# A change to a kernel

A Trainium2 kernel in raw Bass. Each change is traced through the code before it is run; then its result is given, and at the end why.

## The inputs

From the reference program:

~~~python
kernel_name = 'mk_adaln_d1_jaxref_r4_969ac7'
_drawn_inputs = setup_inputs
def setup_inputs(seed: int=0):
    np.random.seed(seed)
    _w = jnp.asarray
    def _L0_attn_setup():
        import jax, jax.numpy as jnp
        import numpy as np
        HIDDEN = 512
        NUM_HEADS = 16
        HEAD_DIM = HIDDEN // NUM_HEADS
        RANK = 64
        BATCH = 1
        SEQ = 512
        key = jax.random.key(seed)
        k1, k2, k3, k4, k5 = jax.random.split(key, 5)
        s_in = 0.02
        return {'hidden_states': jax.random.normal(k1, (BATCH, SEQ, HIDDEN), jnp.float32), 'Wq': jax.random.normal(k2, (RANK, HIDDEN), jnp.float32) * s_in, 'Wk': jax.random.normal(k3, (RANK, HIDDEN), jnp.float32) * s_in, 'Wv': jax.random.normal(k4, (HIDDEN, HIDDEN), jnp.float32) * s_in, 'Wo': jax.random.normal(k5, (HIDDEN, HIDDEN), jnp.float32) * s_in}
    _L0_attn_in = _L0_attn_setup()
    def _L0_ffn_setup():
        import math
        import jax, jax.numpy as jnp
        import numpy as np
        DIM = 512
        RANK = 8
        B, T = (4, 1024)
        def _orthogonal(key, n):
            a = jax.random.normal(key, (n, n), dtype=jnp.float32)
            q, r = jnp.linalg.qr(a)
            q = q * jnp.sign(jnp.diagonal(r))[None, :]
            return q
        key = jax.random.key(seed)
        kx, kf = jax.random.split(key)
        x = jax.random.normal(kx, (B, T, DIM), dtype=jnp.float32)
        fkeys = jax.random.split(kf, RANK)
        factors = jnp.stack([_orthogonal(fkeys[r], DIM) * (r + 1) ** (-0.5) for r in range(RANK)])
        bias = jnp.zeros((DIM,), dtype=jnp.float32)
        return {'x': x, 'factors': factors, 'bias': bias}
    _L0_ffn_in = _L0_ffn_setup()
    _L0_c = _w((lambda *s: np.random.randn(*s).astype(np.float32) * 0.05)(4, 512))
    _L0_wmod = _w((lambda *s: np.random.randn(*s).astype(np.float32) * 0.05)(512, 6 * 512) * 512 ** (-0.5))
    _d = {'L0_attn_hidden_states': _L0_attn_in['hidden_states'], 'L0_attn_Wq': _L0_attn_in['Wq'], 'L0_attn_Wk': _L0_attn_in['Wk'], 'L0_attn_Wv': _L0_attn_in['Wv'], 'L0_attn_Wo': _L0_attn_in['Wo'], 'L0_ffn_factors': _L0_ffn_in['factors'], 'L0_ffn_bias': _L0_ffn_in['bias'], 'L0_c': _L0_c, 'L0_wmod': _L0_wmod}
    _x0 = _d['L0_attn_hidden_states']
    _d['L0_attn_hidden_states'] = jax.random.normal(jax.random.fold_in(jax.random.key(seed), 1), (4, 1024, 512), dtype=_x0.dtype)
    del _x0
    return _d
def setup_inputs(seed=0):
    import zlib
    import numpy as np
    out = dict(_drawn_inputs(seed))
    spreads = {'L0_ffn_bias': (0.0, 0.877)}
    factors = {'L0_attn_Wq': 7.96, 'L0_attn_Wk': 7.449, 'L0_attn_Wv': 7.243, 'L0_attn_Wo': 7.234}
    for name, (base, spread) in spreads.items():
        noise = np.random.default_rng([zlib.crc32(name.encode()), seed]).standard_normal(out[name].shape)
        drawn = base * np.exp(spread * noise) if base else spread * noise
        out[name] = jnp.asarray(drawn.astype(out[name].dtype))
    for name, factor in factors.items():
        out[name] = (out[name] * factor).astype(out[name].dtype)
    return out
~~~

## The kernel

This version passes the check below. Parts that the changes do not touch are left out, as marked.

~~~python
from contextlib import ExitStack
import concourse.bass as bass
from concourse import mybir
F32 = mybir.dt.float32
F32R = mybir.dt.float32r
ACT = mybir.ActivationFunctionType
ALU = mybir.AluOpType
AX_X = mybir.AxisListType.X
P = 128
EPS = 1e-5
GATE_STEPS = 4
GATE_FLOOR = 0.25
SA, CA, GA, SB, CB, GB = range(6)
def adaln_block(nc, x, wqk_t, wv, wo_t, factors, bias, c_t, wmod, out):
    tokens, D = x.shape
    B = c_t.shape[1] // (D // P)
    C = D // P
    TB = tokens // B // P
    T = tokens // P
    PAIRS, PB = T // 2, TB // 2
    KEYS = TB * P
    R = wqk_t.shape[1] // 2
    NF = factors.shape[0]
    HALF = TB // 2
    NS = 3
    FSCALE = 1.0 / float(NF) ** 0.5
    assert (P, D, R, C, TB, B) == (128, 512, 64, 4, 8, 4) and KEYS == 2 * D
    x_pairs = x.rearrange("(g u p) d -> g p u d", u=2, p=P)
    out_pairs = out.rearrange("(g u p) d -> g p u d", u=2, p=P)
    gate_rows = nc.dram_tensor("gate_rows", [2, B, D], F32, kind="Internal").ap()
    with ExitStack() as ctx:
        def sb(name, shape, dt=F32, stack=ctx):
            return stack.enter_context(nc.sbuf_tensor(name, shape, dt))
        def bank(name, columns=D):
            return ctx.enter_context(nc.psum_tensor(name, [P, columns], F32))
        def sem(name):
            return ctx.enter_context(nc.semaphore(name))
        ident = sb("ident", [P, P])
        c_sb = sb("c_sb", [P, C, B])
        silu_den = sb("silu_den", [P, C, B])
        silu_c = sb("silu_c", [P, C, B])
        mod_t = sb("mod_t", [P, B, 4, C])
# ... lines 43 to 56 left out
        bias_bc = sb("bias_bc", [P, D])
        wvo_hi = sb("wvo_hi", [P, C, D], F32R)
        wvo_lo = sb("wvo_lo", [P, C, D], F32R)
        wqk_hi = sb("wqk_hi", [P, C, 2 * R], F32R)
# ... lines 61 to 66 left out
        qk_lo = sb("qk_lo", [P, PB, 2 * P], F32R)
        k_both = sb("k_both", [P, 2 * PB, 2 * P], F32R)
        gates = sb("gates", [P, 2, B, D])
        mod_rows = gates[0:B].rearrange("b a c d -> b (a c) d")
        with ExitStack() as setup:
            sb("under_x", [P, 2 * TB, D], F32, setup)
            sb("under_v_hi", [P, TB, D], F32, setup)
# ... lines 74 to 77 left out
            wqk_raw = sb("wqk_raw", [P, C, 2 * R], F32, setup)
# ... lines 79 to 82 left out
            f_stage = sb("f_stage", [P, NS, 2, D], F32, setup)
            sb("under_sum", [P, TB + C, D], F32, setup)
            f_sum = sb("f_sum", [P, C, D], F32, setup)
        wmod_sb = [wmod_0, wmod_1, wmod_2]
# ... lines 87 to 102 left out
        ps_s = bank("ps_s", KEYS)
        ps_t = [bank("ps_t0"), bank("ps_t1")]
        ps_v = bank("ps_v")
        ps_o = bank("ps_o")
        ps_y = bank("ps_y")
        ps_qk = bank("ps_qk")
        mod_banks = [ps_s[:, 0:D], ps_s[:, D:], ps_o[:], ps_y[:], ps_o[:], ps_y[:]]
        row_of = [0, 1, 2, 4, 5, 6]
        wvo_banks = [ps_v, ps_o, ps_y, ps_qk]
        c_loaded, wqk_loaded, bias_loaded, f0_loaded = (
            sem(n) for n in ("c_loaded", "wqk_loaded", "bias_loaded", "f0_loaded"))
        wmod_loaded = [[sem(f"wmod_loaded{i}_{k}") for k in range(C)] for i in range(3)]
        wv_loaded = [sem(f"wv_loaded{k}") for k in range(C)]
        wo_loaded = [sem(f"wo_loaded{k}") for k in range(C)]
        stage_loaded = [sem(f"stage_loaded{i}") for i in range(NS)]
# ... lines 118 to 120 left out
        gate_stored = [sem("ga_stored"), sem("gb_stored")]
        gate_loaded = [sem("ga_loaded"), sem("gb_loaded")]
        consts_set = sem("consts_set")
        ident_set = sem("ident_set")
        silu_exp, silu_steps = sem("silu_exp"), sem("silu_steps")
        mod_acc = sem("mod_acc")
        rows_done = sem("rows_done")
        mod_tps = sem("mod_tps")
        mod_t_done = sem("mod_t_done")
        wvo_acc, wvo_hi_done, wvo_lo_done = sem("wvo_acc"), sem("wvo_hi_done"), sem("wvo_lo_done")
        wqk_hi_done, wqk_lo_done = sem("wqk_hi_done"), sem("wqk_lo_done")
        f_added, f_hi_done, f_lo_done = sem("f_added"), sem("f_hi_done"), sem("f_lo_done")
        sp_passed, dve_passed, pool_passed = sem("sp_passed"), sem("dve_passed"), sem("pool_passed")
# ... lines 134 to 150 left out
        def wait(eng, semaphore, value):
            if not isinstance(value, int) or value > 0:
                eng.wait_ge(semaphore, value)
        def wait_alone(eng, passed, semaphore, value):
            eng.wait_ge(semaphore, value)
            eng.sem_inc(passed, 1)
        def batch_of(pair):
            return (pair >> 2) & (B - 1)
        def full(ap):
            return ap.bitcast(F32)
        block = ctx.enter_context(nc.Block())
        @block.sync
        def _(sp):
            def load_x(pair):
                if not isinstance(pair, int) or pair > 0:
                    wait_alone(sp, sp_passed, x_loaded, pair * 16)
                slot = (pair & (2 * PB - 1)) * 2
                sp.dma_start(x_ring[:, bass.ds(slot, 2), :], x_pairs[pair]).then_inc(x_loaded, 16)
            def store_pair(pair):
                wait_alone(sp, sp_passed, y_done, 2 * pair + 2)
                if not isinstance(pair, int) or pair > 0:
                    wait_alone(sp, sp_passed, y_stored, pair * 16)
                slot = (pair & (2 * PB - 1)) * 2
                sp.dma_start(out_pairs[pair], x_ring[:, bass.ds(slot, 2), :]).then_inc(y_stored, 16)
            def load_rows(to, source, k, loaded):
                sp.dma_start(to[:, k, :], source[P * k:P * (k + 1), :]).then_inc(loaded[k], 16)
            def load_wmod(i):
                for k in range(C):
                    load_rows(wmod_sb[i], wmod[:, 2 * D * i:2 * D * (i + 1)], k, wmod_loaded[i])
            def spread_gate(i, vector):
                sp.dma_start(gate_rows[i], mod_rows[:, row_of[vector], :]).then_inc(gate_stored[i], 16)
                sp.wait_ge(gate_stored[i], 16)
                sp.dma_start(gates[:, i].rearrange("p b d -> p (b d)"), gate_rows[i].rearrange(
                    "b d -> (b d)").partition_broadcast(P)).then_inc(gate_loaded[i], 16)
            sp.dma_start(c_sb[:].rearrange("p c b -> p (c b)"), c_t).then_inc(c_loaded, 16)
            load_wmod(0)
            load_x(0)
            sp.dma_start(wqk_raw[:], wqk_t.rearrange("(c p) n -> p c n", p=P)).then_inc(wqk_loaded, 16)
            for k in range(C):
                load_rows(wv_raw, wv, k, wv_loaded)
                load_rows(wo_raw, wo_t, k, wo_loaded)
            load_x(1)
            load_wmod(1)
            load_x(2)
            load_x(3)
            load_wmod(2)
            sp.dma_start(bias_bc[:], bias.partition_broadcast(P)).then_inc(bias_loaded, 16)
            load_x(4)
            load_x(5)
            sp.wait_ge(mod_acc, SB + 1)
            sp.dma_start(f_sum[:], factors[0].rearrange("(c p) n -> p c n", p=P)).then_inc(f0_loaded, 16)
            for i in range(2 * (NF - 1)):
                if i == NS:
                    sp.wait_ge(rows_done, 2 + GATE_STEPS)
                    sp.wait_ge(mod_tps, 1)
                    spread_gate(0, GA)
                wait(sp, f_added, i - NS + 1)
                src = factors[1 + i // 2].rearrange("(h c p) n -> h p c n", h=2, p=P)[i % 2]
                sp.dma_start(f_stage[:, i % NS], src).then_inc(stage_loaded[i % NS], 16)
            load_x(6)
            load_x(7)
            sp.wait_ge(rows_done, 4 + 2 * GATE_STEPS)
            sp.wait_ge(mod_tps, 2)
            spread_gate(1, GB)
            def turn_over(pair):
                store_pair(pair)
                wait_alone(sp, sp_passed, y_stored, pair * 16 + 16)
                load_x(pair + 2 * PB)
            turn_over(0)
# ... lines 220 to 230 left out
        def _(pe):
            def three(acc, a, b, first, last):
                (a_hi, a_lo), (b_hi, b_lo) = a, b
                nc.tensor.matmul(acc, a_hi, b_lo, start=first, stop=False)
                nc.tensor.matmul(acc, a_lo, b_hi, start=False, stop=False)
                return nc.tensor.matmul(acc, a_hi, b_hi, start=False, stop=last)
            def transposes(acc, source, n, base=0):
                for i in range(n):
                    last = nc.tensor.transpose(acc[:, P * i:P * (i + 1)],
                                               source[:, P * (base + i):P * (base + i + 1)], ident[:])
                return last
            def modulation(v):
                for k in range(C):
                    pe.wait_ge(wmod_loaded[v // 2][k], 16)
                    last = nc.tensor.matmul(mod_banks[v][0:B, :], silu_c[:, k, :],
                                            wmod_sb[v // 2][:, k, D * (v % 2):D * (v % 2 + 1)],
                                            start=(k == 0), stop=(k == C - 1))
                last.then_inc(mod_acc, 1)
            def modulation_columns(vectors):
                for i, v in enumerate(vectors):
                    for k in range(C):
                        at = (i * C + k) * B
                        last = nc.tensor.transpose(ps_t[0][:, at:at + B], mod_rows[:, row_of[v], P * k:P * (k + 1)],
                                                   ident[0:B, 0:B])
                last.then_inc(mod_tps, 1)
            def transpose_x(q):
                pe.wait_ge(xn_done, q + 1)
                wait(pe, h_f_done, q)
                transposes(ps_t[1], xn, C).then_inc(xt_ps, 1)
            def project_values(q, u):
                pe.wait_ge(h_lo_done, q + 1)
                wait(pe, v_lo_done, q)
                for k in range(C):
                    h = [part[:, k, P * u:P * (u + 1)] for part in (h_hi, h_lo)]
                    last = three(ps_v[:], h, (wvo_hi[:, k, :], wvo_lo[:, k, :]), k == 0, k == C - 1)
                last.then_inc(v_acc, 1)
            def project_qk(pair):
                wait(pe, qk_lo_done, pair)
                for k in range(C):
                    last = three(ps_qk[:, 0:2 * P], (wqk_hi[:, k, :], wqk_lo[:, k, :]),
                                 (h_hi[:, k, :], h_lo[:, k, :]), k == 0, k == C - 1)
                last.then_inc(qk_acc, 1)
            def scores(t, u, pair):
                pe.wait_ge(qs_hi_done, pair + 1)
                pe.wait_ge(qs_lo_done, pair + 1)
                pe.wait_ge(k_hi_done, (pair >> 2) * PB + PB)
                pe.wait_ge(k_lo_done, (pair >> 2) * PB + PB)
                wait(pe, exp_done, t)
                first = ((pair >> 2) & 1) * PB
                for n in range(2):
                    keys = k_both[:, bass.ds(first + 2 * n, 2), :]
                    acc = ps_s[:, D * n:D * (n + 1)]
                    nc.tensor.matmul(acc, qs_lo[:, P * u:P * (u + 1)], keys, start=True, stop=False)
                    last = nc.tensor.matmul(acc, qs_hi[:, P * u:P * (u + 1)], keys, start=False, stop=True)
                last.then_inc(s_acc, 1)
# ... lines 286 to 297 left out
            def attend(t, g, between=None):
# ... lines 299 to 301 left out
                for j in range(TB):
# ... lines 303 to 307 left out
                    last = three(ps_o[:], (pt_hi[:, j, :], pt_lo[:, j, :]), v, j == 0, j == TB - 1)
                last.then_inc(o_acc, 1)
            def feed_forward(t):
                pe.wait_ge(h2_lo_done, t + 1)
                wait(pe, ffn_done, t)
                for k in range(C):
                    last = three(ps_y[:], (h2_hi[:, k, :], h2_lo[:, k, :]),
                                 (f_hi[:, k, :], f_lo[:, k, :]), k == 0, k == C - 1)
                last.then_inc(y_acc, 1)
            def prep_pair(pair):
                for u in range(2):
                    if u:
                        pe.wait_ge(h_lo_done, 2 * pair + 2)
                        project_qk(pair)
                    transpose_x(2 * pair + u + 1)
                    project_values(2 * pair + u, u)
            def step(g, u, prep=True, next_x=True, following=True, older=2):
                t = 2 * g + u
                transpose_probs(t, prep)
                if older == 2:
# ... lines 328 to 335 left out
                if next_x:
                    pe.wait_ge(pt_lo_done, 2 * t + 2)
                    transpose_x(t + TB + 1)
                attend(t, g, t - 1 if older else None)
            pe.wait_ge(silu_steps, 3)
            modulation(SA)
            modulation(CA)
            pe.wait_ge(ident_set, 2)
            transpose_x(0)
            pe.wait_ge(rows_done, 2)
            modulation_columns((SA, CA))
            for k in range(C):
                pe.wait_ge(wv_loaded[k], 16)
                pe.wait_ge(wo_loaded[k], 16)
                for m in range(C):
                    last = nc.tensor.matmul(wvo_banks[m][:], wv_raw[:, k, P * m:P * (m + 1)], wo_raw[:, k, :],
                                            start=(k == 0), stop=(k == C - 1))
                    if k == C - 1:
                        last.then_inc(wvo_acc, 1)
            pe.wait_ge(wqk_lo_done, 1)
            pe.wait_ge(wvo_lo_done, C)
            prep_pair(0)
            modulation(GA)
            modulation(SB)
            with pe.Fori(1, PB) as pair:
                prep_pair(pair)
            scores(0, 0, 0)
            pe.wait_ge(rows_done, 3 + GATE_STEPS)
            modulation(CB)
            modulation(GB)
            pe.wait_ge(mod_t_done, 2)
            pe.wait_ge(rows_done, 4 + GATE_STEPS)
            modulation_columns((SB, CB))
            pe.wait_ge(mod_t_done, 4)
            pe.wait_ge(rows_done, 4 + 2 * GATE_STEPS)
            step(0, 0, older=0)
            step(0, 1, older=1)
            pe.wait_ge(f_hi_done, C)
            pe.wait_ge(f_lo_done, C)
            with pe.Fori(1, PAIRS - PB - 1) as g:
                for u in range(2):
                    step(g, u)
# ... lines 378 to 389 left out
        def _(act):
            def rounded(to, source):
                return nc.scalar.activation(to, source, ACT.Identity)
# ... lines 393 to 397 left out
            def normalize_x(q, u):
                act.wait_ge(nmr1_done, q + 1)
                wait(act, xt_ps, q)
                nc.scalar.activation(xn[:], x_ring[:, q & (2 * TB - 1), :], ACT.Identity,
                                     scale=rstd1[:, u:u + 1], bias=nmr1[:, u:u + 1]).then_inc(xn_done, 1)
            def modulate_x(q, b):
                act.wait_ge(xt_ps, q + 1)
                wait(act, h_lo_done, q)
                modulate(h_f, ps_t[1], b, 0).then_inc(h_f_done, 1)
            def values(q):
                act.wait_ge(v_acc, q + 1)
                rounded(v_hi[:, q & (2 * TB - 1), :], ps_v[:]).then_inc(v_hi_done, 1)
            def qk(pair):
                act.wait_ge(qk_acc, pair + 1)
                rounded(qk_hi[:, pair & (PB - 1), :], ps_qk[:, 0:2 * P]).then_inc(qk_hi_done, 1)
                rounded(k_both[0:R, pair & (2 * PB - 1), :], ps_qk[R:2 * R, 0:2 * P]).then_inc(k_hi_done, 1)
            def pair_q(pair):
                act.wait_ge(qk_hi_done, pair + 1)
                wait(act, s_acc, 2 * pair)
                source = full(qk_hi[0:R, pair & (PB - 1), :])
                rounded(qs_hi[0:R, :], source)
                rounded(qs_hi[R:2 * R, :], source).then_inc(qs_hi_done, 1)
            def exponentials(t, u):
                act.wait_ge(max_done, t + 1)
                nc.scalar.activation(probs[:], ps_s[:], ACT.Exp, bias=negmax[:, u:u + 1],
                                     accum_out=rowsum[:, u:u + 1]).then_inc(exp_done, 1)
# ... lines 424 to 453 left out
                    modulate_x1(t - 1, batch_of(g - 1 + u))
                if next_norm:
                    normalize_x(t + TB + 2, u)
            def prep_pair(pair):
                for u in range(2):
                    q = 2 * pair + u
                    if u:
                        qk(pair)
                    modulate_x(q + 1, batch_of(pair + u))
                    normalize_x(q + 2, u)
                    values(q)
            act.wait_ge(c_loaded, 16)
            nc.scalar.activation(silu_den[:], c_sb[:], ACT.Exp, scale=-1.0).then_inc(silu_exp, 1)
            normalize_x(0, 0)
            act.wait_ge(wqk_loaded, 16)
            rounded(wqk_hi[:], wqk_raw[:]).then_inc(wqk_hi_done, 1)
            act.wait_ge(mod_t_done, 2)
            modulate_x(0, 0)
            normalize_x(1, 1)
            for m in range(C):
                act.wait_ge(wvo_acc, m + 1)
                rounded(wvo_hi[:, m, :], wvo_banks[m][:]).then_inc(wvo_hi_done, 1)
            prep_pair(0)
            with act.Fori(1, PB) as pair:
                prep_pair(pair)
            pair_q(0)
            exponentials(0, 0)
            step(0, 0, older=0)
            act.wait_ge(f_added, 2 * (NF - 1))
            for k in range(C):
                rounded(f_hi[:, k, :], f_sum[:, k, :]).then_inc(f_hi_done, 1)
            act.wait_ge(mod_t_done, 4)
            step(0, 1, older=1)
            with act.Fori(1, PAIRS - PB - 1) as g:
                for u in range(2):
                    step(g, u)
# ... lines 490 to 499 left out
        def _(dve):
            def rest(to, whole, hi):
                return nc.vector.tensor_tensor(to, whole, full(hi), ALU.subtract)
            def x_stats(q, u):
                nc.vector.bn_stats(stats1[:, u, :], x_ring[:, q & (2 * TB - 1), :]).then_inc(stats1_done, 1)
                wait_alone(dve, dve_passed, stats1_done, q + 1)
                nc.vector.bn_aggr(mv1[:, u, :], stats1[:, u, :]).then_inc(mv1_done, 1)
            def h_parts(q, pair, u):
                dve.wait_ge(h_f_done, q + 1)
                wait(dve, qk_acc, pair)
                here = slice(P * u, P * (u + 1))
                nc.vector.tensor_copy(h_hi[:, :, here], h_f[:]).then_inc(h_hi_done, 1)
                dve.wait_ge(h_hi_done, q + 1)
                rest(h_lo[:, :, here], h_f[:], h_hi[:, :, here]).then_inc(h_lo_done, 1)
            def values(q):
                dve.wait_ge(v_hi_done, q + 1)
                slot = q & (2 * TB - 1)
                rest(v_lo[:, slot, :], ps_v[:], v_hi[:, slot, :]).then_inc(v_lo_done, 1)
            def qk(pair):
                dve.wait_ge(qk_hi_done, pair + 1)
                slot = pair & (PB - 1)
                dve.wait_ge(k_hi_done, pair + 1)
                rest(qk_lo[:, slot, :], ps_qk[:, 0:2 * P], qk_hi[:, slot, :]).then_inc(qk_lo_done, 1)
                dve.wait_ge(qk_lo_done, pair + 1)
                nc.vector.tensor_copy(k_both[R:2 * R, pair & (2 * PB - 1), :],
                                      full(qk_lo[R:2 * R, slot, :])).then_inc(k_lo_done, 1)
            def pair_q(pair):
                dve.wait_ge(qk_lo_done, pair + 1)
                wait(dve, s_acc, 2 * pair)
                source = full(qk_lo[0:R, pair & (PB - 1), :])
                nc.vector.tensor_copy(qs_lo[0:R, :], source)
                nc.vector.tensor_copy(qs_lo[R:2 * R, :], source).then_inc(qs_lo_done, 1)
            def row_max(t, u):
                dve.wait_ge(s_acc, t + 1)
                nc.vector.tensor_reduce(negmax[:, u:u + 1], ps_s[:], AX_X, ALU.max,
                                        negate=True).then_inc(max_done, 1)
# ... lines 536 to 556 left out
            def x1_stats(t, u):
                tile = x_ring[:, t & (2 * TB - 1), :]
                wait_alone(dve, dve_passed, x1_done, t + 1)
                nc.vector.bn_stats(stats2[:, u, :], tile).then_inc(stats2_done, 1)
                wait_alone(dve, dve_passed, stats2_done, t + 1)
                nc.vector.bn_aggr(mv2[:, u, :], stats2[:, u, :]).then_inc(mv2_done, 1)
            def ffn_out(t):
                dve.wait_ge(y_acc, t + 1)
                wait(dve, y_done, t)
                nc.vector.scalar_tensor_tensor(out=ffn[:], in0=ps_y[:], scalar=FSCALE, in1=bias_bc[:],
                                               op0=ALU.mult, op1=ALU.add).then_inc(ffn_done, 1)
            def step(g, u, prep=True, next_x=True, next_norm=True, following=True, older=2, last_pair=False):
                t = 2 * g + u
                probs_rest(t, 0)
                if older:
# ... lines 572 to 588 left out
                    h_parts(t + TB + 1, g + u + PB, 1 - u)
                if older:
                    h2_parts(t - 1)
                add_attention(t, u, batch_of(g))
            def prep_pair(pair):
                for u in range(2):
                    q = 2 * pair + u
                    if u:
                        qk(pair)
                    if u == 0:
                        wait_alone(dve, dve_passed, x_loaded, 16 * (pair + 2))
                    x_stats(q + 2, u)
                    h_parts(q + 1, pair + u, 1 - u)
                    values(q)
            nc.vector.memset(minus_half[:], -0.5).then_inc(consts_set, 1)
            dve.wait_ge(silu_exp, 1)
            nc.vector.tensor_scalar(silu_den[:], silu_den[:], 1.0, None, ALU.add).then_inc(silu_steps, 1)
            dve.wait_ge(silu_steps, 1)
            nc.vector.reciprocal(silu_den[:], silu_den[:]).then_inc(silu_steps, 1)
            dve.wait_ge(silu_steps, 2)
            nc.vector.tensor_tensor(silu_c[:], c_sb[:], silu_den[:], ALU.mult).then_inc(silu_steps, 1)
            dve.wait_ge(x_loaded, 16)
            x_stats(0, 0)
            x_stats(1, 1)
            rows = [0]
            def row(v):
                dve.wait_ge(mod_acc, v + 1)
                nc.vector.tensor_copy(mod_rows[:, row_of[v], :], mod_banks[v][0:B, :]).then_inc(rows_done, 1)
                rows[0] += 1
            def gate_row(v):
                dve.wait_ge(mod_acc, v + 1)
                acc, gate, sign = mod_banks[v][0:B, :], mod_rows[:, row_of[v], :], mod_rows[:, row_of[v] + 1, :]
                nc.vector.tensor_scalar(sign, acc, 0.0, 2.0, ALU.is_ge, ALU.mult).then_inc(rows_done, 1)
                dve.wait_ge(rows_done, rows[0] + 1)
                nc.vector.tensor_scalar(sign, sign, -1.0, None, ALU.add).then_inc(rows_done, 1)
                dve.wait_ge(rows_done, rows[0] + 2)
                nc.vector.tensor_tensor(gate, acc, sign, ALU.mult).then_inc(rows_done, 1)
                dve.wait_ge(rows_done, rows[0] + 3)
                nc.vector.scalar_tensor_tensor(out=gate, in0=gate, scalar=GATE_FLOOR, in1=sign,
                                               op0=ALU.max, op1=ALU.mult).then_inc(rows_done, 1)
                rows[0] += GATE_STEPS
            def columns(n):
                dve.wait_ge(mod_tps, n + 1)
                for i in range(2):
                    source = ps_t[0][:, i * C * B:(i + 1) * C * B].rearrange("p (c b) -> p b c", b=B)
                    nc.vector.tensor_scalar(mod_t[:, :, 2 * n + i, :], source, float(i), None,
                                            ALU.add).then_inc(mod_t_done, 1)
            row(SA)
            row(CA)
            columns(0)
            dve.wait_ge(wqk_hi_done, 1)
            rest(wqk_lo[:], wqk_raw[:], wqk_hi[:]).then_inc(wqk_lo_done, 1)
            h_parts(0, 0, 0)
            for m in range(C):
                dve.wait_ge(wvo_hi_done, m + 1)
                rest(wvo_lo[:, m, :], wvo_banks[m][:], wvo_hi[:, m, :]).then_inc(wvo_lo_done, 1)
            prep_pair(0)
            gate_row(GA)
            row(SB)
            with dve.Fori(1, PB) as pair:
                prep_pair(pair)
            pair_q(0)
            row_max(0, 0)
            row(CB)
            columns(1)
            gate_row(GB)
            dve.wait_ge(gate_loaded[0], 16)
            dve.wait_ge(bias_loaded, 16)
            step(0, 0, older=0)
            for k in range(C):
                dve.wait_ge(f_hi_done, k + 1)
                rest(f_lo[:, k, :], f_sum[:, k, :], f_hi[:, k, :]).then_inc(f_lo_done, 1)
            step(0, 1, older=1)
            with dve.Fori(1, PAIRS - PB - 1) as g:
                for u in range(2):
                    step(g, u)
# ... lines 665 to 676 left out
        def _(pool):
            def inverse_std(count, u, mv, ve, rstd, nmr, mv_done, ve_done, rstd_done, nmr_done):
# ... lines 679 to 684 left out
                nc.gpsimd.tensor_scalar(nmr[:, one], mv[:, u, 0:1], rstd[:, one], -1.0,
                                        ALU.mult, ALU.mult).then_inc(nmr_done, 1)
            def of_x(q, u):
                inverse_std(q + 1, u, mv1, ve1, rstd1, nmr1, mv1_done, ve1_done, rstd1_done, nmr1_done)
            def of_x1(t, u):
                inverse_std(t + 1, u, mv2, ve2, rstd2, nmr2, mv2_done, ve2_done, rstd2_done, nmr2_done)
            def result(t, b):
                wait_alone(pool, pool_passed, ffn_done, t + 1)
                nc.gpsimd.tensor_tensor(ffn[:], ffn[:], gates[:, 1, b, :], ALU.mult).then_inc(gated_done, 1)
                wait_alone(pool, pool_passed, gated_done, t + 1)
                tile = x_ring[:, t & (2 * TB - 1), :]
                nc.gpsimd.tensor_tensor(tile, ffn[:], tile, ALU.add).then_inc(y_done, 1)
            def step(g, u, next_norm=True, older=2):
                t = 2 * g + u
                if older == 2:
                    result(t - 2, batch_of(g - 1))
                if next_norm:
                    of_x(t + TB + 2, u)
                of_x1(t, u)
            nc.gpsimd.memset(ident[:], 0.0).then_inc(ident_set, 1)
            pool.wait_ge(ident_set, 1)
            nc.gpsimd.affine_select(out=ident[:], in_=ident[:], compare_op=ALU.not_equal, fill=1.0, base=0,
                                    pattern=[[-1, P]], channel_multiplier=1).then_inc(ident_set, 1)
            pool.wait_ge(consts_set, 1)
            of_x(0, 0)
            of_x(1, 1)
            def add_factor(i):
                pool.wait_ge(f0_loaded, 16)
                pool.wait_ge(stage_loaded[i % NS], 16 * (i // NS + 1))
                wait(pool, f_added, i - 1)
                half = f_sum[:, 2 * (i % 2):2 * (i % 2) + 2, :]
                nc.gpsimd.tensor_tensor(half, half, f_stage[:, i % NS], ALU.add).then_inc(f_added, 1)
            added = 0
            for q in range(2, TB + 2):
                of_x(q, q % 2)
                for _ in range((0, 0, 2, 2, 2, 2, 3, 3)[q - 2]):
                    add_factor(added)
                    added += 1
            step(0, 0, older=0)
            step(0, 1, older=1)
            pool.wait_ge(gate_loaded[1], 16)
            with pool.Fori(1, PAIRS - PB - 1) as g:
                for u in range(2):
# ... lines 728 to 733 left out
_NAMES = ["x", "wqk_t", "wv", "wo_t", "factors", "bias", "c_t", "wmod"]
def kernel(L0_attn_hidden_states, L0_attn_Wq, L0_attn_Wk, L0_attn_Wv, L0_attn_Wo, L0_ffn_factors,
# ... lines 736 to 754 left out
    for name, a in zip(_NAMES, laid_out):
        arrays[f"in_{name}"] = np.ascontiguousarray(a)
        args.append(nc.dram_tensor(f"in_{name}", a.shape, mybir.dt.from_np(a.dtype), kind="ExternalInput").ap())
    args.append(nc.dram_tensor("result", (batch * seq, dim), F32, kind="ExternalOutput").ap())
# ... lines 759 to 762 left out
~~~

## The check

Each version is built for the chip and then run in the instruction-level simulator with its race detector on. The run must end, and the outputs must be finite and agree with the reference within bounds. A version can fail by a data race, a semaphore race, a deadlock, NaN or inf, wrong values, a read of memory that it has not written, or a refusal by the build. The simulator fills memory that was never written with NaN and refuses most reads of bytes that still belong to an earlier tile.

## Change 1, to the kernel above

~~~diff
--- before.py
+++ after.py
@@ -8,7 +8,6 @@
 AX_X = mybir.AxisListType.X
 P = 128
 EPS = 1e-5
-GATE_STEPS = 4
 GATE_FLOOR = 0.25
 SA, CA, GA, SB, CB, GB = range(6)
 def adaln_block(nc, x, wqk_t, wv, wo_t, factors, bias, c_t, wmod, out):
@@ -23,6 +22,7 @@
     NF = factors.shape[0]
     HALF = TB // 2
     NS = 3
+    POOL_ADDS = 10
     FSCALE = 1.0 / float(NF) ** 0.5
     assert (P, D, R, C, TB, B) == (128, 512, 64, 4, 8, 4) and KEYS == 2 * D
     x_pairs = x.rearrange("(g u p) d -> g p u d", u=2, p=P)
@@ -67,7 +67,9 @@
         qk_lo = sb("qk_lo", [P, PB, 2 * P], F32R)
         k_both = sb("k_both", [P, 2 * PB, 2 * P], F32R)
         gates = sb("gates", [P, 2, B, D])
-        mod_rows = gates[0:B].rearrange("b a c d -> b (a c) d")
+        gate_row = [gates[0:B, 1, i, :] for i in range(2)]
+        gate_cols = sb("gate_cols", [P, 2, C * B])
+        gate_sign = sb("gate_sign", [P, 2, C * B])
         with ExitStack() as setup:
             sb("under_x", [P, 2 * TB, D], F32, setup)
             sb("under_v_hi", [P, TB, D], F32, setup)
@@ -106,8 +108,8 @@
         ps_o = bank("ps_o")
         ps_y = bank("ps_y")
         ps_qk = bank("ps_qk")
-        mod_banks = [ps_s[:, 0:D], ps_s[:, D:], ps_o[:], ps_y[:], ps_o[:], ps_y[:]]
-        row_of = [0, 1, 2, 4, 5, 6]
+        mod_cols = [(ps_s if v < CB else ps_y)[:, v * C * B:(v + 1) * C * B] for v in range(6)]
+        gate_banks = [ps_o, ps_y]
         wvo_banks = [ps_v, ps_o, ps_y, ps_qk]
         c_loaded, wqk_loaded, bias_loaded, f0_loaded = (
             sem(n) for n in ("c_loaded", "wqk_loaded", "bias_loaded", "f0_loaded"))
@@ -124,9 +126,10 @@
         ident_set = sem("ident_set")
         silu_exp, silu_steps = sem("silu_exp"), sem("silu_steps")
         mod_acc = sem("mod_acc")
-        rows_done = sem("rows_done")
-        mod_tps = sem("mod_tps")
         mod_t_done = sem("mod_t_done")
+        gate_steps = [sem("ga_steps"), sem("gb_steps")]
+        gate_tps = [sem("ga_tps"), sem("gb_tps")]
+        gate_row_done = [sem("ga_row_done"), sem("gb_row_done")]
         wvo_acc, wvo_hi_done, wvo_lo_done = sem("wvo_acc"), sem("wvo_hi_done"), sem("wvo_lo_done")
         wqk_hi_done, wqk_lo_done = sem("wqk_hi_done"), sem("wqk_lo_done")
         f_added, f_hi_done, f_lo_done = sem("f_added"), sem("f_hi_done"), sem("f_lo_done")
@@ -177,41 +180,45 @@
             def load_wmod(i):
                 for k in range(C):
                     load_rows(wmod_sb[i], wmod[:, 2 * D * i:2 * D * (i + 1)], k, wmod_loaded[i])
-            def spread_gate(i, vector):
-                sp.dma_start(gate_rows[i], mod_rows[:, row_of[vector], :]).then_inc(gate_stored[i], 16)
+            def spread_gate(i):
+                sp.wait_ge(gate_row_done[i], 1)
+                sp.dma_start(gate_rows[i], gate_row[i]).then_inc(gate_stored[i], 16)
                 sp.wait_ge(gate_stored[i], 16)
                 sp.dma_start(gates[:, i].rearrange("p b d -> p (b d)"), gate_rows[i].rearrange(
                     "b d -> (b d)").partition_broadcast(P)).then_inc(gate_loaded[i], 16)
-            sp.dma_start(c_sb[:].rearrange("p c b -> p (c b)"), c_t).then_inc(c_loaded, 16)
-            load_wmod(0)
-            load_x(0)
-            sp.dma_start(wqk_raw[:], wqk_t.rearrange("(c p) n -> p c n", p=P)).then_inc(wqk_loaded, 16)
-            for k in range(C):
+            def load_v_and_o(k):
                 load_rows(wv_raw, wv, k, wv_loaded)
                 load_rows(wo_raw, wo_t, k, wo_loaded)
+            def load_factor(i):
+                wait(sp, f_added, i - NS + 1)
+                src = factors[1 + i // 2].rearrange("(h c p) n -> h p c n", h=2, p=P)[i % 2]
+                sp.dma_start(f_stage[:, i % NS], src).then_inc(stage_loaded[i % NS], 16)
+            sp.dma_start(c_sb[:].rearrange("p c b -> p (c b)"), c_t).then_inc(c_loaded, 16)
+            load_v_and_o(0)
+            load_v_and_o(1)
+            load_x(0)
+            load_v_and_o(2)
+            load_wmod(0)
+            load_v_and_o(3)
+            sp.dma_start(wqk_raw[:], wqk_t.rearrange("(c p) n -> p c n", p=P)).then_inc(wqk_loaded, 16)
             load_x(1)
             load_wmod(1)
             load_x(2)
             load_x(3)
-            load_wmod(2)
-            sp.dma_start(bias_bc[:], bias.partition_broadcast(P)).then_inc(bias_loaded, 16)
-            load_x(4)
-            load_x(5)
             sp.wait_ge(mod_acc, SB + 1)
             sp.dma_start(f_sum[:], factors[0].rearrange("(c p) n -> p c n", p=P)).then_inc(f0_loaded, 16)
-            for i in range(2 * (NF - 1)):
-                if i == NS:
-                    sp.wait_ge(rows_done, 2 + GATE_STEPS)
-                    sp.wait_ge(mod_tps, 1)
-                    spread_gate(0, GA)
-                wait(sp, f_added, i - NS + 1)
-                src = factors[1 + i // 2].rearrange("(h c p) n -> h p c n", h=2, p=P)[i % 2]
-                sp.dma_start(f_stage[:, i % NS], src).then_inc(stage_loaded[i % NS], 16)
+            load_x(4)
+            for i in range(4):
+                load_factor(i)
+            spread_gate(0)
+            load_wmod(2)
+            load_x(5)
+            sp.dma_start(bias_bc[:], bias.partition_broadcast(P)).then_inc(bias_loaded, 16)
+            for i in range(4, 2 * (NF - 1)):
+                load_factor(i)
             load_x(6)
+            spread_gate(1)
             load_x(7)
-            sp.wait_ge(rows_done, 4 + 2 * GATE_STEPS)
-            sp.wait_ge(mod_tps, 2)
-            spread_gate(1, GB)
             def turn_over(pair):
                 store_pair(pair)
                 wait_alone(sp, sp_passed, y_stored, pair * 16 + 16)
@@ -240,19 +247,20 @@
                                                source[:, P * (base + i):P * (base + i + 1)], ident[:])
                 return last
             def modulation(v):
+                for m in range(C):
+                    for k in range(C):
+                        pe.wait_ge(wmod_loaded[v // 2][k], 16)
+                        at = D * (v % 2) + P * m
+                        last = nc.tensor.matmul(mod_cols[v][:, B * m:B * (m + 1)],
+                                                wmod_sb[v // 2][:, k, at:at + P], silu_c[:, k, :],
+                                                start=(k == 0), stop=(k == C - 1))
+                last.then_inc(mod_acc, 1)
+            def transpose_gate(i):
+                pe.wait_ge(gate_steps[i], 4)
                 for k in range(C):
-                    pe.wait_ge(wmod_loaded[v // 2][k], 16)
-                    last = nc.tensor.matmul(mod_banks[v][0:B, :], silu_c[:, k, :],
-                                            wmod_sb[v // 2][:, k, D * (v % 2):D * (v % 2 + 1)],
-                                            start=(k == 0), stop=(k == C - 1))
-                last.then_inc(mod_acc, 1)
-            def modulation_columns(vectors):
-                for i, v in enumerate(vectors):
-                    for k in range(C):
-                        at = (i * C + k) * B
-                        last = nc.tensor.transpose(ps_t[0][:, at:at + B], mod_rows[:, row_of[v], P * k:P * (k + 1)],
-                                                   ident[0:B, 0:B])
-                last.then_inc(mod_tps, 1)
+                    last = nc.tensor.transpose(gate_banks[i][0:B, P * k:P * (k + 1)],
+                                               gate_cols[:, i, B * k:B * (k + 1)], ident[:])
+                last.then_inc(gate_tps[i], 1)
             def transpose_x(q):
                 pe.wait_ge(xn_done, q + 1)
                 wait(pe, h_f_done, q)
@@ -261,6 +269,8 @@
                 pe.wait_ge(h_lo_done, q + 1)
                 wait(pe, v_lo_done, q)
                 for k in range(C):
+                    if isinstance(q, int) and q == 0:
+                        pe.wait_ge(wvo_lo_done, k + 1)
                     h = [part[:, k, P * u:P * (u + 1)] for part in (h_hi, h_lo)]
                     last = three(ps_v[:], h, (wvo_hi[:, k, :], wvo_lo[:, k, :]), k == 0, k == C - 1)
                 last.then_inc(v_acc, 1)
@@ -308,20 +318,23 @@
                     last = three(ps_o[:], (pt_hi[:, j, :], pt_lo[:, j, :]), v, j == 0, j == TB - 1)
                 last.then_inc(o_acc, 1)
             def feed_forward(t):
+                pe.wait_ge(f_lo_done, C)
                 pe.wait_ge(h2_lo_done, t + 1)
                 wait(pe, ffn_done, t)
                 for k in range(C):
                     last = three(ps_y[:], (h2_hi[:, k, :], h2_lo[:, k, :]),
                                  (f_hi[:, k, :], f_lo[:, k, :]), k == 0, k == C - 1)
                 last.then_inc(y_acc, 1)
-            def prep_pair(pair):
+            def prep_pair(pair, first_scores=False):
                 for u in range(2):
                     if u:
                         pe.wait_ge(h_lo_done, 2 * pair + 2)
                         project_qk(pair)
                     transpose_x(2 * pair + u + 1)
+                    if u and first_scores:
+                        scores(0, 0, 0)
                     project_values(2 * pair + u, u)
-            def step(g, u, prep=True, next_x=True, following=True, older=2):
+            def step(g, u, prep=True, next_x=True, following=True, older=2, aside=None):
                 t = 2 * g + u
                 transpose_probs(t, prep)
                 if older == 2:
@@ -336,15 +349,10 @@
                 if next_x:
                     pe.wait_ge(pt_lo_done, 2 * t + 2)
                     transpose_x(t + TB + 1)
+                if aside is not None:
+                    aside()
                 attend(t, g, t - 1 if older else None)
-            pe.wait_ge(silu_steps, 3)
-            modulation(SA)
-            modulation(CA)
-            pe.wait_ge(ident_set, 2)
-            transpose_x(0)
-            pe.wait_ge(rows_done, 2)
-            modulation_columns((SA, CA))
-            for k in range(C):
+            def project_weights(k):
                 pe.wait_ge(wv_loaded[k], 16)
                 pe.wait_ge(wo_loaded[k], 16)
                 for m in range(C):
@@ -352,26 +360,31 @@
                                             start=(k == 0), stop=(k == C - 1))
                     if k == C - 1:
                         last.then_inc(wvo_acc, 1)
+            def second_modulations():
+                modulation(CB)
+                modulation(GB)
+            for k in range(C - 1):
+                project_weights(k)
+            pe.wait_ge(ident_set, 2)
+            transpose_x(0)
+            pe.wait_ge(silu_steps, 3)
+            modulation(SA)
+            modulation(CA)
+            project_weights(C - 1)
             pe.wait_ge(wqk_lo_done, 1)
-            pe.wait_ge(wvo_lo_done, C)
             prep_pair(0)
             modulation(GA)
             modulation(SB)
-            with pe.Fori(1, PB) as pair:
+            prep_pair(1)
+            transpose_gate(0)
+            with pe.Fori(2, PB - 1) as pair:
                 prep_pair(pair)
-            scores(0, 0, 0)
-            pe.wait_ge(rows_done, 3 + GATE_STEPS)
-            modulation(CB)
-            modulation(GB)
-            pe.wait_ge(mod_t_done, 2)
-            pe.wait_ge(rows_done, 4 + GATE_STEPS)
-            modulation_columns((SB, CB))
-            pe.wait_ge(mod_t_done, 4)
-            pe.wait_ge(rows_done, 4 + 2 * GATE_STEPS)
-            step(0, 0, older=0)
-            step(0, 1, older=1)
-            pe.wait_ge(f_hi_done, C)
-            pe.wait_ge(f_lo_done, C)
+            pe.wait_ge(mod_t_done, 3)
+            prep_pair(PB - 1, first_scores=True)
+            pe.wait_ge(gate_row_done[0], 1)
+            step(0, 0, older=0, aside=second_modulations)
+            step(0, 1, older=1, aside=lambda: transpose_gate(1))
+            pe.wait_ge(gate_row_done[1], 1)
             with pe.Fori(1, PAIRS - PB - 1) as g:
                 for u in range(2):
                     step(g, u)
@@ -454,36 +467,39 @@
                     modulate_x1(t - 1, batch_of(g - 1 + u))
                 if next_norm:
                     normalize_x(t + TB + 2, u)
-            def prep_pair(pair):
+            def prep_pair(pair, first_scores=False):
                 for u in range(2):
                     q = 2 * pair + u
                     if u:
                         qk(pair)
+                        if first_scores:
+                            pair_q(0)
                     modulate_x(q + 1, batch_of(pair + u))
                     normalize_x(q + 2, u)
+                    if u and first_scores:
+                        exponentials(0, 0)
                     values(q)
             act.wait_ge(c_loaded, 16)
             nc.scalar.activation(silu_den[:], c_sb[:], ACT.Exp, scale=-1.0).then_inc(silu_exp, 1)
             normalize_x(0, 0)
-            act.wait_ge(wqk_loaded, 16)
-            rounded(wqk_hi[:], wqk_raw[:]).then_inc(wqk_hi_done, 1)
             act.wait_ge(mod_t_done, 2)
             modulate_x(0, 0)
             normalize_x(1, 1)
+            act.wait_ge(wqk_loaded, 16)
+            rounded(wqk_hi[:], wqk_raw[:]).then_inc(wqk_hi_done, 1)
             for m in range(C):
                 act.wait_ge(wvo_acc, m + 1)
                 rounded(wvo_hi[:, m, :], wvo_banks[m][:]).then_inc(wvo_hi_done, 1)
             prep_pair(0)
-            with act.Fori(1, PB) as pair:
+            with act.Fori(1, PB - 1) as pair:
                 prep_pair(pair)
-            pair_q(0)
-            exponentials(0, 0)
+            prep_pair(PB - 1, first_scores=True)
             step(0, 0, older=0)
+            act.wait_ge(mod_t_done, 4)
+            step(0, 1, older=1)
             act.wait_ge(f_added, 2 * (NF - 1))
             for k in range(C):
                 rounded(f_hi[:, k, :], f_sum[:, k, :]).then_inc(f_hi_done, 1)
-            act.wait_ge(mod_t_done, 4)
-            step(0, 1, older=1)
             with act.Fori(1, PAIRS - PB - 1) as g:
                 for u in range(2):
                     step(g, u)
@@ -565,7 +581,8 @@
                 wait(dve, y_done, t)
                 nc.vector.scalar_tensor_tensor(out=ffn[:], in0=ps_y[:], scalar=FSCALE, in1=bias_bc[:],
                                                op0=ALU.mult, op1=ALU.add).then_inc(ffn_done, 1)
-            def step(g, u, prep=True, next_x=True, next_norm=True, following=True, older=2, last_pair=False):
+            def step(g, u, prep=True, next_x=True, next_norm=True, following=True, older=2, last_pair=False,
+                     aside=None):
                 t = 2 * g + u
                 probs_rest(t, 0)
                 if older:
@@ -589,15 +606,21 @@
                     h_parts(t + TB + 1, g + u + PB, 1 - u)
                 if older:
                     h2_parts(t - 1)
+                if aside is not None:
+                    aside()
                 add_attention(t, u, batch_of(g))
-            def prep_pair(pair):
+            def prep_pair(pair, first_scores=False):
                 for u in range(2):
                     q = 2 * pair + u
                     if u:
                         qk(pair)
+                        if first_scores:
+                            pair_q(0)
                     if u == 0:
                         wait_alone(dve, dve_passed, x_loaded, 16 * (pair + 2))
                     x_stats(q + 2, u)
+                    if u and first_scores:
+                        row_max(0, 0)
                     h_parts(q + 1, pair + u, 1 - u)
                     values(q)
             nc.vector.memset(minus_half[:], -0.5).then_inc(consts_set, 1)
@@ -610,32 +633,34 @@
             dve.wait_ge(x_loaded, 16)
             x_stats(0, 0)
             x_stats(1, 1)
-            rows = [0]
-            def row(v):
+            def columns(v, at, plus):
                 dve.wait_ge(mod_acc, v + 1)
-                nc.vector.tensor_copy(mod_rows[:, row_of[v], :], mod_banks[v][0:B, :]).then_inc(rows_done, 1)
-                rows[0] += 1
-            def gate_row(v):
+                nc.vector.tensor_scalar(mod_t[:, :, at, :], mod_cols[v].rearrange("p (c b) -> p b c", b=B),
+                                        plus, None, ALU.add).then_inc(mod_t_done, 1)
+            def gate_columns(i, v):
                 dve.wait_ge(mod_acc, v + 1)
-                acc, gate, sign = mod_banks[v][0:B, :], mod_rows[:, row_of[v], :], mod_rows[:, row_of[v] + 1, :]
-                nc.vector.tensor_scalar(sign, acc, 0.0, 2.0, ALU.is_ge, ALU.mult).then_inc(rows_done, 1)
-                dve.wait_ge(rows_done, rows[0] + 1)
-                nc.vector.tensor_scalar(sign, sign, -1.0, None, ALU.add).then_inc(rows_done, 1)
-                dve.wait_ge(rows_done, rows[0] + 2)
-                nc.vector.tensor_tensor(gate, acc, sign, ALU.mult).then_inc(rows_done, 1)
-                dve.wait_ge(rows_done, rows[0] + 3)
+                gate, sign, steps = gate_cols[:, i, :], gate_sign[:, i, :], gate_steps[i]
+                nc.vector.tensor_scalar(sign, mod_cols[v], 0.0, 2.0, ALU.is_ge, ALU.mult).then_inc(steps, 1)
+                dve.wait_ge(steps, 1)
+                nc.vector.tensor_scalar(sign, sign, -1.0, None, ALU.add).then_inc(steps, 1)
+                dve.wait_ge(steps, 2)
+                nc.vector.tensor_tensor(gate, mod_cols[v], sign, ALU.mult).then_inc(steps, 1)
+                dve.wait_ge(steps, 3)
                 nc.vector.scalar_tensor_tensor(out=gate, in0=gate, scalar=GATE_FLOOR, in1=sign,
-                                               op0=ALU.max, op1=ALU.mult).then_inc(rows_done, 1)
-                rows[0] += GATE_STEPS
-            def columns(n):
-                dve.wait_ge(mod_tps, n + 1)
-                for i in range(2):
-                    source = ps_t[0][:, i * C * B:(i + 1) * C * B].rearrange("p (c b) -> p b c", b=B)
-                    nc.vector.tensor_scalar(mod_t[:, :, 2 * n + i, :], source, float(i), None,
-                                            ALU.add).then_inc(mod_t_done, 1)
-            row(SA)
-            row(CA)
-            columns(0)
+                                               op0=ALU.max, op1=ALU.mult).then_inc(steps, 1)
+            def gate_to_row(i):
+                dve.wait_ge(gate_tps[i], 1)
+                nc.vector.tensor_copy(gate_row[i], gate_banks[i][0:B, :]).then_inc(gate_row_done[i], 1)
+            def second_modulations():
+                columns(CB, 3, 1.0)
+                gate_columns(1, GB)
+            def add_factor(i):
+                dve.wait_ge(stage_loaded[i % NS], 16 * (i // NS + 1))
+                dve.wait_ge(f_added, i)
+                half = f_sum[:, 2 * (i % 2):2 * (i % 2) + 2, :]
+                nc.vector.tensor_tensor(half, half, f_stage[:, i % NS], ALU.add).then_inc(f_added, 1)
+            columns(SA, 0, 0.0)
+            columns(CA, 1, 1.0)
             dve.wait_ge(wqk_hi_done, 1)
             rest(wqk_lo[:], wqk_raw[:], wqk_hi[:]).then_inc(wqk_lo_done, 1)
             h_parts(0, 0, 0)
@@ -643,22 +668,22 @@
                 dve.wait_ge(wvo_hi_done, m + 1)
                 rest(wvo_lo[:, m, :], wvo_banks[m][:], wvo_hi[:, m, :]).then_inc(wvo_lo_done, 1)
             prep_pair(0)
-            gate_row(GA)
-            row(SB)
-            with dve.Fori(1, PB) as pair:
+            gate_columns(0, GA)
+            columns(SB, 2, 0.0)
+            prep_pair(1)
+            gate_to_row(0)
+            with dve.Fori(2, PB - 1) as pair:
                 prep_pair(pair)
-            pair_q(0)
-            row_max(0, 0)
-            row(CB)
-            columns(1)
-            gate_row(GB)
+            prep_pair(PB - 1, first_scores=True)
             dve.wait_ge(gate_loaded[0], 16)
             dve.wait_ge(bias_loaded, 16)
-            step(0, 0, older=0)
+            step(0, 0, older=0, aside=second_modulations)
+            step(0, 1, older=1, aside=lambda: gate_to_row(1))
+            for i in range(POOL_ADDS, 2 * (NF - 1)):
+                add_factor(i)
             for k in range(C):
                 dve.wait_ge(f_hi_done, k + 1)
                 rest(f_lo[:, k, :], f_sum[:, k, :], f_hi[:, k, :]).then_inc(f_lo_done, 1)
-            step(0, 1, older=1)
             with dve.Fori(1, PAIRS - PB - 1) as g:
                 for u in range(2):
                     step(g, u)
@@ -694,10 +719,9 @@
                 wait_alone(pool, pool_passed, gated_done, t + 1)
                 tile = x_ring[:, t & (2 * TB - 1), :]
                 nc.gpsimd.tensor_tensor(tile, ffn[:], tile, ALU.add).then_inc(y_done, 1)
-            def step(g, u, next_norm=True, older=2):
+            def step(g, u, next_norm=True):
                 t = 2 * g + u
-                if older == 2:
-                    result(t - 2, batch_of(g - 1))
+                result(t - 2, batch_of(g - 1))
                 if next_norm:
                     of_x(t + TB + 2, u)
                 of_x1(t, u)
@@ -714,14 +738,20 @@
                 wait(pool, f_added, i - 1)
                 half = f_sum[:, 2 * (i % 2):2 * (i % 2) + 2, :]
                 nc.gpsimd.tensor_tensor(half, half, f_stage[:, i % NS], ALU.add).then_inc(f_added, 1)
-            added = 0
+            added = [0]
+            def add_factors(n):
+                for _ in range(n):
+                    add_factor(added[0])
+                    added[0] += 1
             for q in range(2, TB + 2):
                 of_x(q, q % 2)
-                for _ in range((0, 0, 2, 2, 2, 2, 3, 3)[q - 2]):
-                    add_factor(added)
-                    added += 1
-            step(0, 0, older=0)
-            step(0, 1, older=1)
+                add_factors((0, 0, 0, 0, 1, 1, 1, 1)[q - 2])
+            of_x(TB + 2, 0)
+            add_factors(3)
+            of_x1(0, 0)
+            of_x(TB + 3, 1)
+            add_factors(POOL_ADDS - added[0])
+            of_x1(1, 1)
             pool.wait_ge(gate_loaded[1], 16)
             with pool.Fori(1, PAIRS - PB - 1) as g:
                 for u in range(2):
~~~

### Trace

1. The diff, in order.
 - Constants: `GATE_STEPS` goes and `POOL_ADDS = 10` arrives.
 - SBUF: `mod_rows` becomes `gate_row[i] = gates[0:B, 1, i, :]`, plus `gate_cols` and `gate_sign`, each [128, 2, 16] F32.
 - PSUM: `mod_cols[v]` is 16 columns of `ps_s` for v = 0..3 and of `ps_y` for v = 4, 5. `gate_banks` is `ps_o`, `ps_y`.
 - Semaphores: `rows_done` and `mod_tps` go. `gate_steps`, `gate_tps` and `gate_row_done` come, two each.
 - SP: loads are reordered, factors are split 4 + 10, and `spread_gate` waits on `gate_row_done`.
 - PE: modulation is column-form. `transpose_gate`, per-k `wvo_lo_done` waits, a wait in `feed_forward`, `first_scores` and `aside` are new.
 - ACT: `wqk_hi` moves later, the first scores move into pair 3, and `f_hi` comes after `step(0, 1)`.
 - DVE: new `columns`, `gate_columns`, `gate_to_row`, and four factor adds.
 - Pool: ten adds, and the first two steps are unrolled.

2. Shapes of the new modulation. The stationary operand is `wmod_sb[v // 2][:, k, at:at + P]`, [128, 128]; the moving one is `silu_c[:, k, :]`, [128, 4]. The output is [128, 4] at `B * m`. For v = 1, m = 3, `at` = 512 + 384 = 896, ending at 1024, inside the 2D-wide slice. All are F32 and the output is in PSUM. `columns` reads 16 columns as (c b) with c = m, which matches `mod_t`. Each m group opens with `start=True`, clearing written bits of the 2 KiB bank, but earlier groups are closed and their data stays. The values hold.

3. The gate transpose. `gate_cols[:, i, 4k:4k+4]` is [128, 4], the identity is 128x128, and the output is [4, 128] at partitions 0..3. Four of these fill 512 columns, one bank. `gate_to_row` copies [4, 512]. `spread_gate(0)` stores `gates[0:4, 1, 0]` and then writes `gates[:, 0]`, which is disjoint. `spread_gate(1)` overwrites `gates[:, 1]` only after `gate_stored[1]` reaches 16, and row 0 was stored earlier. Nothing is lost here.

4. Could the early `project_values(0, 0)` overwrite a wvo bank still being read? At k = 0 it writes `ps_v` after `wvo_lo_done >= 1`. That is DVE's read of `wvo_banks[0]` = `ps_v`, itself after ACT's read. By k = 3 the count is 4, so `ps_qk` and `ps_o` are free before `project_qk(0)` and `transpose_gate(0)`.

5. Factor adds and deadlock. 2(NF - 1) is 14 if NF is 8, as RANK = 8 gives. Pool adds 4 in its loop, then 3, then 3, making 10; DVE adds 10..13 with `dve.wait_ge(f_added, i)`, a single chain. SP's `load_factor(3)` needs `f_added >= 1`, given after `of_x(6)`, which needs pair 3, already loaded. `load_factor(13)` needs 11, given by DVE after `step(0, 1)`; that step's x statistics use pair 5, queued before factor 4. `spread_gate(0)` needs DVE past `prep_pair(1)`, with pairs 0..2 loaded. No cycle is visible.

6. The early scores. `scores(0, 0, 0)` in pair 3 needs `k_lo_done >= 4`, `k_hi_done >= 4` and both qs halves. ACT and DVE issue `qk(3)` then `pair_q(0)` before anything that needs the scores. `exponentials` waits on `row_max`, which waits only on `s_acc`. PE's preceding `mod_t_done >= 3` orders DVE's reads of `ps_s` for SA, CA, GA and SB before the overwrite.

7. Is `ps_s` shared unsafely between neighbouring modulations? Each `mod_cols[v]` with v < 4 lies in columns 16v..16v+15, bytes 64v..64v+63, all in bank 0 of `ps_s`, on all four quadrants. PE issues `modulation(SA)`, `modulation(CA)` back to back. CA's only waits are `wmod_loaded[0][k] >= 16`, already met by SA. SA's last matmul makes `mod_acc` 1, and DVE's `columns(SA, 0, 0.0)` waits exactly for `mod_acc >= 1` before reading bytes 0..63. PE is meanwhile writing bytes 64..127 of that bank with 16 matmuls. No increment of DVE gates CA, and DVE does not wait for 2 before the SA read. The old code put SA in bank 0 and CA in the other bank of `ps_s`.

8. Does disjointness of columns excuse it? The Trainium skill's PSUM page says a TensorE write and a VectorE read in one bank and quadrant at the same time raise a collision even for disjoint columns, with readers mostly getting wrong data, and that PSUM is to be guarded by bank and quadrant. Byte disjointness does not close the question.

9. Could DVE be too late to overlap? Before `columns(SA)` it has `x_stats(0, 0)` and `x_stats(1, 1)`, needing only `load_x(0)`. That load is issued before `load_wmod(0)`, and PE also runs three `project_weights` first. DVE is therefore plausibly parked on `mod_acc`. Even if it is late, no semaphore orders the two.

10. The same pattern elsewhere. `modulation(GA)` then `modulation(SB)`: `gate_columns(0, GA)` waits for 3 and reads `ps_s` bytes 128..191 twice, while PE writes bytes 192..255 of the same bank. The old banks were `ps_o` and `ps_y`. Then `modulation(CB)` and `modulation(GB)` share `ps_y`: `columns(CB, 3, 1.0)` waits for 5 while GB's matmuls run. `transpose_gate(1)` into `ps_y` is safe, since `gate_steps[1] >= 4` follows both DVE reads. `ps_o` for gate 0 is safe through `gate_row_done[0]`.

11. Overlaid setup memory. `wmod_2` is now loaded later and read inside `step(0, 0)`, and `f_sum` and `f_stage` are read past `step(0, 1)`. What they overlay lies in left-out lines, as do the insides of `step`, `attend`, `h2_parts` and `add_attention`, so no conclusion is drawn.

12. Weighing. Shapes, counts, gate rows and the progress of all queues hold in the printed lines. The fault is the unordered PE write and DVE read in one PSUM bank, first at CA against `columns(SA)`, then at SB and at GB. It is met before any output value. The remaining doubt is whether the detector judges PSUM by bank or by bytes. A data race of the bank kind is forecast.

Verdict before the run: it fails with a data race (chance of passing: 24 in 100).

### Result

The version failed with a data race.

~~~text
PsumBankConflict: PSUM bank conflict (core 0): DVE READ(ps_s) and the earlier PE WRITE(ps_s) both use PSUM bank 0, partitions 0-31, and nothing orders them: the earlier instruction is PE instruction #41 and engine DVE is only synchronized with PE instructions through #32.
Prior Instruction I-311 :  PE Matmult wait:S[wmod_loaded0_0]>=16 out=[dt.float32@ps_s_set+24:[[1024, 128], [1, 4]]] in=[dt.float32@silu_c_set:[[16, 128], [1, 4]], dt.float32@wmod_0_set+768:[[4096, 128], [1, 128]]] start_tensor_calc=True stop_tensor_calc=False tile_size=(128, 128) tile_position=(0, 0) 
Current Instruction I-2932 : DVE TensorScalarPtr wait:S[mod_acc]>=1 out=[dt.float32@mod_t_set:[[64, 128], [16, 4], [1, 4]]] in=[dt.float32@ps_s_set:[[1024, 128], [1, 4], [4, 4]], 0] op0=AluOpType.add reverse0=False op1=AluOpType.bypass reverse1=False apply_transpose=False is_tensor_scalar_addr=False is_scalar_tensor_tensor=False is_tensor_tensor_scan=False negate_second_output=False  update:S[mod_t_done]++1
~~~

## Trying a fix

Step 7 found this fault: I-311, PE instruction #41, is a CA matmul into bank 0 of `ps_s`, and I-2932 is the read of `columns(SA, 0, 0.0)`, released by `mod_acc` 1. Each reader must wait for both vectors of its pair; step 10's SB and GB cases need the same.

~~~diff
--- before.py
+++ after.py
@@ -635,9 +635,9 @@
             x_stats(1, 1)
             def columns(v, at, plus):
-                dve.wait_ge(mod_acc, v + 1)
+                dve.wait_ge(mod_acc, (v | 1) + 1)
                 nc.vector.tensor_scalar(mod_t[:, :, at, :], mod_cols[v].rearrange("p (c b) -> p b c", b=B),
                                         plus, None, ALU.add).then_inc(mod_t_done, 1)
             def gate_columns(i, v):
-                dve.wait_ge(mod_acc, v + 1)
+                dve.wait_ge(mod_acc, (v | 1) + 1)
                 gate, sign, steps = gate_cols[:, i, :], gate_sign[:, i, :], gate_steps[i]
                 nc.vector.tensor_scalar(sign, mod_cols[v], 0.0, 2.0, ALU.is_ge, ALU.mult).then_inc(steps, 1)
~~~

The waits become 2, 2, 4, 4, 6 and 6, so each DVE read follows both modulations that PE issues back to back in its bank. No second modulation of a pair waits for DVE, so no new cycle arises. `mod_t_done >= 3` still guards the scores. The main risk is a hidden fault in the left-out overlays, chiefly the later reads of `wmod_2`, `f_sum` and `f_stage`. Chance of passing: 73 in 100.

The patched version failed with a data race.

~~~text
RaceCondition: Single-core race (core 0)
WRITE(pt_hi) without proper synchronization with prior op WRITE(wmod_2) that updates wmod_loaded2_0 to 16, but this WRITE only waited on wmod_loaded2_0 >= 0. The prior op is SDMA packets on HWDGE queue of SP (qSPDynamicHW) engines 0,1,2,3,4,5,6,7,8,9,10,11,12,13,14,15 (#30 on engine 0).
Prior Instruction I-94 :  SP DMACopy out=[dt.float32@wmod_2_set:[[4096, 128], [1, 1024]]] in=[dt.float32@in_wmod_set+2048:[[3072, 128], [1, 1024]]] queue=qSPDynamicHW mode=Copy oob_is_err=True cce_op=AluOpType.bypass single_packet=False ant_dge_precooked=True  update:S[wmod_loaded2_0]+=16
Current Instruction I-2179 : ACT Activation wait:S[pt_ps]>=1 out=[dt.float32r@pt_hi_set:[[1024, 128], [1, 512]]] in=[dt.float32@ps_t0_set:[[512, 128], [1, 512]], 0, 1, 0] func=ActivationFunctionType.Identity  update:S[pt_hi_done]++1
~~~

### A second try, on top of the first

The bank conflict is gone and a fault it hid now shows. I-94 loads `wmod_2` row block k = 0 and adds 16 to `wmod_loaded2_0`; I-2179 writes `pt_hi` over those bytes, having waited only for `pt_ps >= 1`. On PE the change moved CB and GB from before `step(0, 0)` to its `aside`, behind `transpose_probs(0, prep)`. That call likely raises `pt_ps`, so ACT is released while the load can be in flight and PE has yet to read the weights. The repair is to put the loads and all reads of `wmod_2` ahead of that increment. Calling `second_modulations()` on PE just before `step(0, 0)` does so, through its four waits and PE order; an ACT wait on the loads alone would leave PE's reads open. DVE's `aside` stays: it reads only `ps_y`.

~~~diff
--- before.py
+++ after.py
@@ -383,5 +383,6 @@
             prep_pair(PB - 1, first_scores=True)
             pe.wait_ge(gate_row_done[0], 1)
-            step(0, 0, older=0, aside=second_modulations)
+            second_modulations()
+            step(0, 0, older=0)
             step(0, 1, older=1, aside=lambda: transpose_gate(1))
             pe.wait_ge(gate_row_done[1], 1)
~~~

PE now waits for all four `wmod_2` loads and reads them before any `pt_ps` increment, so `pt_hi` is ordered behind both. SP reaches those loads after `spread_gate(0)` and `f_added >= 1`, neither needing `step(0, 0)`, so no cycle appears. `ps_y` stays untouched until `gate_steps[1] >= 4`. The remaining risk is another left-out overlay: `f_sum` and `f_stage` are now used past `step(0, 1)`, whose writes once followed the factor adds. Chance of passing: 60 in 100.

The patched version passed the check.

The pass confirms that both message faults are cured: PE now waits for SP's loads of `wmod_2` and reads it before `step(0, 0)`. The overlap of CB and GB with that step is given up. That `transpose_probs` raises `pt_ps` was a guess at left-out lines, and that `ps_y` stays untouched until `gate_steps[1] >= 4` rests on left-out lines of `transpose_probs`, `step` and `attend` too. "it reads only `ps_y`" is false: DVE's `aside` also reads `gate_cols` and `gate_sign`. The GA with SB and CB with GB waits were not tested alone; the patched version was not run on a chip.

## Why change 1 failed

The deciding rule, in both the first message and the Trainium skill's PSUM page, is that order between two engines is needed per bank and quadrant, even for disjoint columns. The kernel before the change had SA and CA in the two banks of `ps_s`, and the later pairs in `ps_o` and `ps_y`.

The second fault follows the rule for reused SBUF bytes: a new write must be ordered after the load into them and after every read of what was loaded. Before the change, PE ran CB and GB before `step(0, 0)`, and with them the waits on `wmod_loaded`.

A chip would be harmed when the PE write and the DVE read overlap: the skill reports an error status and mostly wrong data for the reader. Not run there.

The trace in hindsight. Steps 7 and 8 decided the first fault, and the message settles the doubt in step 12, since the detector judges by bank and quadrant. Step 9's DVE "plausibly parked" was a guess about timing and was not needed.

Step 11 saw that `wmod_2` is loaded later and read inside `step(0, 0)`, and drew no conclusion because the layout is left out. The second fault lay there, hidden by the first. Its worry over `f_sum` and `f_stage` was not borne out by the passing run.

The further pairs in step 10, GA with SB and CB with GB, were reported by no run. In the patched version their reads wait for 4 and 6.

To carry over. When several matmul results are packed into one PSUM bank, check that each read by another engine and each PE write in that bank that touch the same 32-partition quadrant are ordered, by a wait on either side, even where their columns differ. When work on a staged buffer is moved later, check what else is written over that buffer's bytes in the meantime.
